# A change to a kernel

A Trainium2 kernel in raw Bass. Each change is traced through the code before it is run; then its result is given, and at the end why.

## The inputs

The reference program's inputs, by name, type and shape:

~~~text
dense_ctx: float32 [512, 16]
ids: int32 [512, 40]
tbl_0: float32 [12500, 32]
tbl_1: float32 [12500, 32]
tbl_2: float32 [1250, 32]
tbl_3: float32 [12500, 32]
tbl_4: float32 [125000, 32]
tbl_5: float32 [12500, 32]
tbl_6: float32 [12500, 32]
tbl_7: float32 [1000, 32]
tbl_8: float32 [1250, 32]
tbl_9: float32 [1000, 32]
tbl_10: float32 [1250, 32]
tbl_11: float32 [1250, 32]
tbl_12: float32 [125000, 32]
tbl_13: float32 [12500, 32]
tbl_14: float32 [12500, 32]
tbl_15: float32 [1000, 32]
tbl_16: float32 [1250, 32]
tbl_17: float32 [1000, 32]
tbl_18: float32 [1000, 32]
tbl_19: float32 [1000, 32]
tbl_20: float32 [12500, 32]
tbl_21: float32 [1000, 32]
tbl_22: float32 [1000, 32]
tbl_23: float32 [1250, 32]
tbl_24: float32 [12500, 32]
tbl_25: float32 [1000, 32]
tbl_26: float32 [1000, 32]
tbl_27: float32 [1250, 32]
tbl_28: float32 [1250, 32]
tbl_29: float32 [1000, 32]
tbl_30: float32 [125000, 32]
tbl_31: float32 [125000, 32]
tbl_32: float32 [12500, 32]
tbl_33: float32 [1000, 32]
tbl_34: float32 [12500, 32]
tbl_35: float32 [1000, 32]
tbl_36: float32 [125000, 32]
tbl_37: float32 [125000, 32]
tbl_38: float32 [1000, 32]
tbl_39: float32 [1000, 32]
W_top1: float32 [416, 512]
b_top1: float32 [512]
W_top2: float32 [512, 256]
b_top2: float32 [256]
W_top3: float32 [256, 1]
L0_rec_wq0: float32 [1, 40, 32]
L0_rec_wk0: float32 [1, 40, 32]
L0_rec_wv0: float32 [1, 40, 32]
L0_rec_cw0: float32 [1, 1600, 200]
L0_rec_wq1: float32 [1, 200, 32]
L0_rec_wk1: float32 [1, 40, 32]
L0_rec_wv1: float32 [1, 40, 32]
L0_rec_cw1: float32 [1, 8000, 200]
~~~

## The kernel

This version passes the check below.

~~~python
from contextlib import ExitStack
import concourse.bass as bass
from concourse import mybir
F32 = mybir.dt.float32
BF16 = mybir.dt.bfloat16
I32 = mybir.dt.int32
ALU = mybir.AluOpType
ACT = mybir.ActivationFunctionType
AX = mybir.AxisListType
P = 128
B = 512
F = 40
K = 32
J = 200
G = J
CH = B // P
Q = 4
STEPS = P // Q
KH = 2
KL = K // KH
F8 = 8
FG = F // F8
U = Q * KH
NPAIR = KH * FG * Q // 2
GRP = KH * FG
C0 = F * F
CT = (C0 + P - 1) // P
XG = 4
XGS = [range(0, 4), range(4, 7), range(7, 10), range(10, CT)]
TG = len(XGS)
GT = 3
GP = (G + GT - 1) // GT
R1 = GT * F
NRND = (FG + 1) // 2
TERMS = 8
A_OF = [0, 1, 2, 0, 1, 0]
T_OF = [0, 0, 0, 1, 1, 2, 3, 4]
NT = 5
H1 = 512
H2 = 256
DD = 16
ZC = [(0, 0, P), (1, P, J - P)]
BANKS = 2
CW = {"a": 0, "q": 1, "v": 2, "a1": 3, "v1": 4}
KA = 3
KB = 5
KD = 2
KPREP = 16
SEG = STEPS // 2
PEEL = 4
KPL = 4
PIECE = 17
def dlrm_cin_tower(nc, dense_t, ids, tables, w_k, wq1_t, cw0, cw1, w1, b1, w2, b2, w3,
                   ident_c, zsel_c, rsel_c, diag_c, f8sel_c, onesq_c, y):
    scr_t = nc.dram_tensor("scr_t", (2, P, NT, G), BF16, kind="Internal").ap()
    scr_a = nc.dram_tensor("scr_a", (P, 3, SEG * F), BF16, kind="Internal").ap()
    scr_v = nc.dram_tensor("scr_v", (P, F * SEG), F32, kind="Internal").ap()
    scr_s = nc.dram_tensor("scr_s", (CH, R1, P, GP), F32, kind="Internal").ap()
    with ExitStack() as ctx:
        z0_t = ctx.enter_context(nc.sbuf_tensor("z0_t", [P, 2, B], F32))
        z1_t = ctx.enter_context(nc.sbuf_tensor("z1_t", [P, 2, B], F32))
        cin_pipeline(nc, ids, tables, w_k, wq1_t, cw0, ident_c, zsel_c, rsel_c, diag_c, f8sel_c, onesq_c,
                     scr_t, scr_a, scr_v, scr_s, z0_t)
        dense_layers(nc, dense_t, cw1, w1, b1, w2, b2, w3, ident_c, scr_s, z0_t, z1_t, y)
def cin_pipeline(nc, ids, tables, w_k, wq1_t, cw0, ident_c, zsel_c, rsel_c, diag_c, f8sel_c, onesq_c,
                 scr_t, scr_a, scr_v, scr_s, z0_t):
    with ExitStack() as ctx:
        def sb(name, shape, dt=F32):
            return ctx.enter_context(nc.sbuf_tensor(name, shape, dt))
        def psum(name):
            return ctx.enter_context(nc.psum_tensor(name, [P, 512], F32))
        def sem(name):
            return ctx.enter_context(nc.semaphore(name))
        ident = sb("ident", [P, P])
        zsel = sb("zsel", [P, KH, K])
        rsel = sb("rsel", [P, U, P])
        diag = sb("diag", [P, KL, F8], BF16)
        f8sel = sb("f8sel", [P, F8])
        onesq = sb("onesq", [P, Q])
        wk = sb("wk", [P, 5, F])
        wq1 = sb("wq1", [P, G])
        cw0_sb = sb("cw0_sb", [P, CT, J])
        ids_sb = sb("ids_sb", [P, F], I32)
        emb = sb("emb", [P, F * K])
        a0 = sb("a0", [P, STEPS, F])
        q0 = sb("q0", [P, STEPS, F])
        v0 = sb("v0", [P, STEPS, F])
        m0 = sb("m0", [P, STEPS, F])
        ext = sb("ext", [P, 4, STEPS])
        a_terms = sb("a_terms", [P, U, STEPS, F], BF16)
        vrow = sb("vrow", [P, 2, U * FG, SEG])
        emb_k = sb("emb_k", [P, F, STEPS])
        a1_f = sb("a1_f", [P, SEG, F])
        m_tmp = sb("m_tmp", [P, SEG, F])
        v1_k = sb("v1_k", [P, F, SEG])
        a_split = sb("a_split", [P, 3, SEG, F], BF16)
        prob = [sb(f"prob{i}", [P, F, F]) for i in range(2)]
        zr0 = sb("zr0", [P, 2, F])
        xt = sb("xt", [P, 2, XG * P])
        out0 = sb("out0", [P, J])
        t_f = sb("t_f", [P, G])
        t_d = sb("t_d", [P, G])
        m_u = sb("m_u", [P, G])
        m_f = sb("m_f", [P, G])
        t_split = sb("t_split", [P, NT, G], BF16)
        t_rows = [sb(f"t_rows{i}", [P, U, G], BF16) for i in range(2)]
        a_diag = sb("a_diag", [P, KH, Q, FG, KL * F8], BF16)
        ex = [sb(f"ex{i}", [P, GRP, Q, G]) for i in range(2)]
        rz = sb("rz", [P, G])
        vst = [sb(f"vst{i}", [P, U * FG, F8]) for i in range(2)]
        s_st = sb("s_st", [P, GT, FG, GP])
        ps_phi = [psum(f"ps_phi{i}") for i in range(BANKS)]
        ps_z = psum("ps_z")
        ps_r = [psum(f"ps_r{i}") for i in range(2)]
        ps_s = psum("ps_s")
        ps_x = psum("ps_x")
        ps_o = psum("ps_o")
        consts_in = sem("consts_in")
        cleared = sem("cleared")
        ids_in = sem("ids_in")
        emb_in = sem("emb_in")
        prep_seq = sem("prep_seq")
        a_out = sem("a_out")
        a_in = sem("a_in")
        v_out = sem("v_out")
        v_in = sem("v_in")
        emb_taken = sem("emb_taken")
        logit_seq = sem("logit_seq")
        x_ready = sem("x_ready")
        a_seq = sem("a_seq")
        l0_exp = sem("l0_exp")
        xt_ps = sem("xt_ps")
        xt_sb = sem("xt_sb")
        main_done = sem("main_done")
        out0_ready = sem("out0_ready")
        z0_ps = sem("z0_ps")
        z0_sb = sem("z0_sb")
        b_seq = sem("b_seq")
        split_seq = sem("split_seq")
        t_out = sem("t_out")
        t_in = [sem(f"t_in{i}") for i in range(2)]
        diag_ready = sem("diag_ready")
        phi_ready = sem("phi_ready")
        ex_ready = sem("ex_ready")
        z_ready = sem("z_ready")
        rz_ready = sem("rz_ready")
        rrep_ready = sem("rrep_ready")
        norm_done = sem("norm_done")
        vst_ready = sem("vst_ready")
        s_ps = sem("s_ps")
        s_sb = sem("s_sb")
        s_out = sem("s_out")
        pool_turn = sem("pool_turn")
        sp_turn = sem("sp_turn")
        block = ctx.enter_context(nc.Block())
        def pipeline(eng, tick, extra=None):
            def segment(c, h):
                for s in range(PEEL):
                    tick(c, h, SEG * h + s - 3, (s + 1) % 2)
                    if extra:
                        extra(c, h, s)
                with eng.Fori(0, (SEG - PEEL) // 2) as it:
                    tick(c, h, it * 2 + (SEG * h + PEEL - 3), 1)
                    tick(c, h, it * 2 + (SEG * h + PEEL - 2), 0)
            segment(0, 0)
            segment(0, 1)
            with eng.Fori(1, CH) as c:
                segment(c, 0)
                segment(c, 1)
            for t in range(STEPS - 3, STEPS + 1):
                tick(CH - 1, 1, t, t % 2)
        def on(c, b):
            return not (isinstance(c, int) and isinstance(b, int)) or 0 <= c * STEPS + b < B // Q
        def early(c, b, n):
            return isinstance(c, int) and isinstance(b, int) and c * STEPS + b < n
        def after(c, b, per, more):
            return chunks(c, STEPS * per, b * per + more)
        def chunks(c, per, more=0):
            return c * per + (more + 1)
        def start_at_one(eng, *sems):
            for s in sems:
                eng.sem_inc(s, 1)
        def at(b):
            return bass.ds(b % STEPS if isinstance(b, int) else b, 1)
        def chunk_of(c, b):
            return c - 1 if isinstance(b, int) and b < 0 else c
        def prepared(c, b, per):
            return chunks(c, 2 * per, (b // SEG + 1) * per)
        def half_of(b, h):
            if isinstance(b, int):
                return b % STEPS // SEG, bass.ds(b % SEG, 1)
            return h, bass.ds(b - SEG * h, 1)
        @block.sync
        def _(sp):
            start_at_one(sp, a_out, v_out, a_in, v_in, t_out, t_in[0], t_in[1], s_out)
            for q in range(Q):
                sp.dma_start(wk[K * q:K * q + K], w_k).then_inc(consts_in, 16)
                sp.dma_start(wq1[K * q:K * q + K], wq1_t).then_inc(consts_in, 16)
            for dst, src in ((ident, ident_c), (zsel, zsel_c), (rsel, rsel_c), (diag, diag_c), (f8sel, f8sel_c),
                             (onesq, onesq_c), (cw0_sb, cw0)):
                sp.dma_start(dst[:], src).then_inc(consts_in, 16)
            def store_prepared(c, h):
                half = chunks(c, 2 * 16, (h + 1) * 16)
                sp.wait_ge(prep_seq, chunks(c, 2 * KPREP, (h + 1) * KPREP))
                sp.dma_start(scr_a, a_split[:].rearrange("p t s f -> p t (s f)")).then_inc(a_out, 16)
                sp.dma_start(scr_v, v1_k[:].rearrange("p f s -> p (f s)")).then_inc(v_out, 16)
                sp.wait_ge(a_out, half)
                sp.sem_inc(sp_turn, 1)
                if not early(c, h, 2):
                    sp.wait_ge(diag_ready, after(c, SEG * (h - 1), KD, 0))
                    sp.sem_inc(sp_turn, 1)
                    sp.wait_ge(vst_ready, after(c, SEG * (h - 1), 1, 0))
                    sp.sem_inc(sp_turn, 1)
                for m, a in enumerate(A_OF):
                    sp.dma_start(a_terms[KL * m:KL * m + KL, :, SEG * h:SEG * h + SEG].rearrange("k u s f -> k u (s f)"),
                                 scr_a[:, a].rearrange("(u k) n -> k u n", k=KL)).then_inc(a_in, 16)
                sp.wait_ge(v_out, half)
                sp.dma_start(vrow[:, h].rearrange("p (u n) s -> p u (n s)", u=U),
                             scr_v.rearrange("(u k) (e n) -> (k e) u n", u=U, e=F8)).then_inc(v_in, 16)
            def next_half(c, h, s):
                if s == PEEL - 1:
                    store_prepared(*((c, 1) if h == 0 else (c + 1, 0)))
            def tick(c, h, t, par):
                b = t - 1
                if on(c, b):
                    sp.wait_ge(s_sb, after(c, b, NRND, NRND))
                    sp.sem_inc(sp_turn, 1)
                    for q in range(Q):
                        src = s_st[K * q:K * q + F8].rearrange("e t g n -> e (t g) n")
                        row = b % STEPS + K * q if isinstance(b, int) else b + K * q
                        dst = scr_s[bass.ds(chunk_of(c, b), 1), :, bass.ds(row, 1)]
                        dst = dst.rearrange("o (x e) b g -> e (o x) (b g)", e=F8)
                        sp.dma_start(dst, src).then_inc(s_out, 16)
                b = t + 2
                if on(c, b):
                    sp.wait_ge(b_seq, after(c, b, KB, KB))
                    sp.sem_inc(sp_turn, 1)
                    sp.wait_ge(split_seq, after(c, b, KPL, KPL))
                    sp.dma_start(scr_t[par], t_split[:]).then_inc(t_out, 16)
                    sp.wait_ge(t_out, after(c, b, 16, 16))
                    sp.sem_inc(sp_turn, 1)
                    if not early(c, b, 2):
                        sp.wait_ge(phi_ready, after(c, b, NPAIR, -NPAIR))
                        sp.sem_inc(sp_turn, 1)
                    for m, s in enumerate(T_OF):
                        sp.dma_start(t_rows[par][KL * m:KL * m + KL],
                                     scr_t[par, :, s].rearrange("(u k) g -> k u g", k=KL)).then_inc(t_in[par], 16)
            store_prepared(0, 0)
            pipeline(sp, tick, next_half)
            sp.wait_ge(s_out, CH * STEPS * 16 * Q + 1)
        @block.gpsimd
        def _(pool):
            start_at_one(pool, logit_seq, x_ready, vst_ready, split_seq)
            pool.wait_ge(consts_in, 16 * 15)
            def gather(c, fields):
                if fields[0] == 0:
                    pool.dma_start(ids_sb[:], ids[bass.ds(c, 1)].rearrange("o p f -> (o p) f")).then_inc(ids_in, 16)
                    pool.wait_ge(ids_in, c * 16 + 16)
                    pool.wait_ge(emb_taken, chunks(c, 1))
                    pool.sem_inc(pool_turn, 1)
                for f in fields:
                    nc.gpsimd.indirect_dma_start(
                        out=emb[:, f * K:f * K + K], out_offset=None, in_=tables[f],
                        in_offset=bass.IndirectOffsetOnAxis(ap=ids_sb[:, f:f + 1], axis=0)).then_inc(emb_in, 16)
            def next_rows(c, h, s):
                n = F // PEEL
                if h == 0:
                    gather(c + 1, range(n * s, n * s + n))
            def tick(c, h, t, par):
                n, l, a = t, t + 2, t + 3
                x = prob[1 - par]
                if on(c, a):
                    if not early(c, a, 2):
                        pool.wait_ge(xt_ps, after(c, a, TG, -TG))
                    if isinstance(a, int):
                        pool.wait_ge(prep_seq, prepared(c, a, KPREP))
                    nc.gpsimd.tensor_tensor(x[:],
                                            a0[:, at(a)].rearrange("p o f -> p (o f)").unsqueeze(2).to_broadcast([P, F, F]),
                                            q0[:, at(a)].to_broadcast([P, F, F]),
                                            ALU.mult).then_inc(logit_seq, 1)
                    pool.wait_ge(logit_seq, after(c, a, 2, 1))
                    nc.gpsimd.tensor_tensor(x[:], x[:], m0[:, at(a)].to_broadcast([P, F, F]),
                                            ALU.subtract).then_inc(logit_seq, 1)
                if on(c, n):
                    if not early(c, n, 2):
                        pool.wait_ge(s_ps, after(c, n, NRND, -NRND))
                    if isinstance(n, int):
                        pool.wait_ge(v_in, prepared(c, n, 16))
                    hn, bn = half_of(n, h)
                    nc.gpsimd.tensor_tensor(vst[par][:],
                                            vrow[:, hn, :, bn].to_broadcast([P, U * FG, F8]),
                                            f8sel[:].unsqueeze(1).to_broadcast([P, U * FG, F8]),
                                            ALU.mult).then_inc(vst_ready, 1)
                if on(c, l):
                    pool.wait_ge(b_seq, after(c, l, KB, 1))
                    pool.wait_ge(t_out, after(c, l, 16, 0))
                    pool.sem_inc(pool_turn, 1)
                    nc.gpsimd.tensor_copy(t_split[:, 0], t_f[:]).then_inc(split_seq, 1)
                    pool.wait_ge(split_seq, after(c, l, KPL, 1))
                    nc.gpsimd.tensor_tensor(t_d[:], t_f[:], t_split[:, 0], ALU.subtract).then_inc(split_seq, 1)
                    pool.wait_ge(split_seq, after(c, l, KPL, 2))
                    pool.sem_inc(pool_turn, 1)
                    nc.gpsimd.tensor_copy(t_split[:, 1], t_d[:]).then_inc(split_seq, 1)
                    pool.wait_ge(split_seq, after(c, l, KPL, 3))
                    nc.gpsimd.tensor_tensor(t_split[:, 2], t_d[:], t_split[:, 1], ALU.subtract).then_inc(split_seq, 1)
                if on(c, a):
                    pool.wait_ge(a_seq, after(c, a, KA, KA))
                    nc.gpsimd.tensor_tensor(x[:], x[:],
                                            v0[:, at(a)].rearrange("p o f -> p (o f)").unsqueeze(2).to_broadcast([P, F, F]),
                                            ALU.mult).then_inc(x_ready, 1)
            gather(0, range(F))
            pipeline(pool, tick, next_rows)
            pool.wait_ge(emb_in, (CH + 1) * 16 * F)
        @block.vector
        def _(dve):
            start_at_one(dve, prep_seq, emb_taken, a_seq, b_seq, diag_ready, rz_ready, norm_done)
            dve.memset(a_terms[6 * KL:P].rearrange("p u s f -> p (u s f)"), -1.0).then_inc(cleared, 1)
            dve.memset(ps_s[:], 0.0).then_inc(cleared, 1)
            dve.memset(ps_o[:], 0.0).then_inc(cleared, 1)
            dve.wait_ge(consts_in, 16 * 15)
            def prepare(c, h, part):
                done = [(0, 5, 9, 14)[part]]
                def then(ins):
                    done[0] += 1
                    ins.then_inc(prep_seq, 1)
                def prior():
                    dve.wait_ge(prep_seq, chunks(c, 2 * KPREP, h * KPREP + done[0]))
                def w(name):
                    return wk[:, CW[name]].unsqueeze(1).to_broadcast([P, SEG, F])
                here = slice(SEG * h, SEG * h + SEG)
                a_h, q_h, v_h, m_h = (x[:, here] for x in (a0, q0, v0, m0))
                hi0, lo0, hi1, lo1 = (ext[:, i, here] for i in range(4))
                def over_fields(x):
                    return x.unsqueeze(2).to_broadcast([P, SEG, F])
                if part == 0:
                    if h == 0:
                        dve.wait_ge(emb_in, c * (16 * F) + 16 * F)
                        nc.vector.transpose(emb_k[:].rearrange("p f s -> p (f s)"), emb[:]).then_inc(emb_taken, 1)
                        dve.wait_ge(emb_taken, chunks(c, 1, 1))
                    if not early(c, h, 2):
                        dve.wait_ge(x_ready, after(c, SEG * (h - 1), 1, 0))
                    if not early(c, h, 1):
                        dve.wait_ge(a_out, chunks(c, 2 * 16, h * 16))
                        dve.wait_ge(v_out, chunks(c, 2 * 16, h * 16))
                    rows = emb_k[:, :, here]
                    by_step = rows.rearrange("p f s -> p s f")
                    then(nc.vector.tensor_tensor(a_h, by_step, w("a"), ALU.mult))
                    then(nc.vector.tensor_tensor(q_h, by_step, w("q"), ALU.mult))
                    then(nc.vector.tensor_tensor(v_h, by_step, w("v"), ALU.mult))
                    then(nc.vector.tensor_tensor(a1_f[:], by_step, w("a1"), ALU.mult))
                    then(nc.vector.tensor_tensor(v1_k[:], rows, wk[:, CW["v1"]].unsqueeze(2).to_broadcast([P, F, SEG]),
                                                 ALU.mult))
                if part == 1:
                    prior()
                    then(nc.vector.tensor_reduce(hi0, a_h, AX.X, ALU.max))
                    then(nc.vector.tensor_reduce(lo0, a_h, AX.X, ALU.min))
                    then(nc.vector.tensor_reduce(hi1, a1_f[:], AX.X, ALU.max))
                    then(nc.vector.tensor_reduce(lo1, a1_f[:], AX.X, ALU.min))
                if part == 2:
                    prior()
                    then(nc.vector.tensor_tensor(m_tmp[:], q_h, over_fields(hi0), ALU.mult))
                    then(nc.vector.tensor_tensor(m_h, q_h, over_fields(lo0), ALU.mult))
                    then(nc.vector.tensor_copy(split(0), by_group(a1_f[:])))
                    prior()
                    then(nc.vector.tensor_tensor(m_h, m_h, m_tmp[:], ALU.max))
                    then(nc.vector.tensor_tensor(by_group(a1_f[:]), by_group(a1_f[:]), split(0), ALU.subtract))
                if part == 3:
                    prior()
                    then(nc.vector.tensor_copy(split(1), by_group(a1_f[:])))
                    prior()
                    then(nc.vector.tensor_tensor(split(2), by_group(a1_f[:]), split(1), ALU.subtract))
            def by_group(x):
                return x.rearrange("p s (e g) -> p s g e", e=F8)
            def split(i):
                return a_split[:, i].rearrange("p s (g e) -> p s g e", e=F8)
            def next_half(c, h, s):
                prepare(*((c, 1) if h == 0 else (c + 1, 0)), s)
            def make_diag(c, b, kh):
                if isinstance(b, int):
                    dve.wait_ge(a_in, prepared(c, b, 16 * len(A_OF)))
                if not early(c, b, 1):
                    dve.wait_ge(phi_ready, after(c, b, NPAIR, -NPAIR + NPAIR // KH * (kh + 1)))
                mask = diag[:].unsqueeze(1).to_broadcast([P, FG, KL, F8])
                for q in range(Q):
                    src = a_terms[:, q * KH + kh, at(b)].rearrange("p o (g e) -> p (o g) e", e=F8)
                    last = nc.vector.tensor_tensor(a_diag[:, kh, q].rearrange("p g (k e) -> p g k e", e=F8), mask,
                                                   src.unsqueeze(2).to_broadcast([P, FG, KL, F8]), ALU.mult)
                last.then_inc(diag_ready, 1)
            def tick(c, h, t, par):
                n, m, a, l, d = t, t - 1, t + 3, t + 2, t + 1
                x = prob[1 - par]
                def normalise(r):
                    if on(c, m):
                        kh, qh = divmod(r, 2)
                        dve.wait_ge(rrep_ready, after(c, m, 4, r + 1))
                        e = ex[1 - par][:, kh * FG:kh * FG + FG, 2 * qh:2 * qh + 2, :].rearrange("p g q n -> p g (q n)")
                        nc.vector.tensor_tensor(e, e, ps_r[r % 2][:, 0:2 * G].unsqueeze(1).to_broadcast([P, FG, 2 * G]),
                                                ALU.mult).then_inc(norm_done, 1)
                if on(c, m):
                    dve.wait_ge(z_ready, after(c, m, 1, 1))
                    dve.wait_ge(rrep_ready, after(c, m, 4, 0))
                    nc.vector.reciprocal(rz[:], ps_z[:, 0:G]).then_inc(rz_ready, 1)
                normalise(0)
                normalise(1)
                if on(c, n):
                    make_diag(c, n, 1)
                normalise(2)
                normalise(3)
                if on(c, l):
                    dve.wait_ge(out0_ready, after(c, l, 1, 1))
                    dve.wait_ge(split_seq, after(c, l, KPL, 0))
                    nc.vector.tensor_tensor(t_f[:], out0[:], wq1[:], ALU.mult).then_inc(b_seq, 1)
                if on(c, a):
                    dve.wait_ge(l0_exp, after(c, a, 1, 1))
                    nc.vector.tensor_reduce(zr0[:, 0], x[:].rearrange("p f g -> p g f"), AX.X, ALU.add).then_inc(a_seq, 1)
                if on(c, l):
                    dve.wait_ge(b_seq, after(c, l, KB, 1))
                    nc.vector.tensor_scalar(m_u[:], t_f[:], ext[:, 2, at(l)], None, ALU.mult).then_inc(b_seq, 1)
                if on(c, a):
                    dve.wait_ge(a_seq, after(c, a, KA, 1))
                    nc.vector.reciprocal(zr0[:, 1], zr0[:, 0]).then_inc(a_seq, 1)
                if on(c, l):
                    dve.wait_ge(b_seq, after(c, l, KB, 2))
                    nc.vector.scalar_tensor_tensor(out=m_f[:], in0=t_f[:], scalar=ext[:, 3, at(l)], in1=m_u[:],
                                                   op0=ALU.mult, op1=ALU.max).then_inc(b_seq, 1)
                if on(c, a):
                    dve.wait_ge(a_seq, after(c, a, KA, 2))
                    nc.vector.tensor_tensor(x[:], x[:], zr0[:, 1].unsqueeze(1).to_broadcast([P, F, F]),
                                            ALU.mult).then_inc(a_seq, 1)
                if on(c, l):
                    dve.wait_ge(b_seq, after(c, l, KB, 3))
                    dve.wait_ge(t_out, after(c, l, 16, 0))
                    nc.vector.tensor_copy(t_split[:, 3], m_f[:]).then_inc(b_seq, 1)
                if on(c, d):
                    make_diag(c, d, 0)
                if on(c, l):
                    dve.wait_ge(b_seq, after(c, l, KB, 4))
                    nc.vector.tensor_tensor(t_split[:, 4], m_f[:], t_split[:, 3], ALU.subtract).then_inc(b_seq, 1)
            dve.wait_ge(cleared, 3)
            for part in range(4):
                prepare(0, 0, part)
            pipeline(dve, tick, next_half)
        @block.scalar
        def _(act):
            start_at_one(act, l0_exp, xt_sb, out0_ready, z0_sb, ex_ready, s_sb)
            act.wait_ge(cleared, 3)
            def tick(c, h, t, par):
                n, m, a, l = t, t - 1, t + 3, t + 2
                def sums(rnd):
                    w = min(2, FG - 2 * rnd)
                    act.wait_ge(s_ps, after(c, m, NRND, rnd + 1))
                    if rnd == 0:
                        act.wait_ge(s_out, after(c, m, 16 * Q, 0))
                    nc.scalar.copy(s_st[:].rearrange("p t g n -> p g t n")[:, 2 * rnd:2 * rnd + w],
                                   ps_s[:].rearrange("p (g x) -> p g x", g=2)[:, 0:w, 0:GT * GP]
                                   .rearrange("p g (t n) -> p g t n", t=GT)).then_inc(s_sb, 1)
                for j in range(GRP):
                    if on(c, n):
                        for p in (2 * j, 2 * j + 1):
                            if p == 0 and not early(c, n, 2):
                                act.wait_ge(s_ps, after(c, n, NRND, -NRND))
                            act.wait_ge(phi_ready, after(c, n, NPAIR, p + 1))
                            qh = p % 2
                            nc.scalar.activation(
                                ex[par][:, j, 2 * qh:2 * qh + 2, :].rearrange("p q g -> p (q g)"),
                                ps_phi[p % BANKS][:, 0:2 * G], ACT.Exp).then_inc(ex_ready, 1)
                    if on(c, l) and j < TG:
                        act.wait_ge(xt_ps, after(c, l, TG, j + 1))
                        if not (early(c, l, 1) and j < 2):
                            act.wait_ge(main_done, after(c, l, TG, j - 1))
                        cols = P * (len(XGS[j]) - (j == TG - 1))
                        ins = nc.scalar.copy(xt[:, j % 2, 0:cols], ps_x[:, 0:cols])
                        if j == TG - 1:
                            rows = C0 - (CT - 1) * P
                            ins = nc.scalar.copy(xt[0:rows, j % 2, cols:cols + P], ps_x[0:rows, cols:cols + P])
                        ins.then_inc(xt_sb, 1)
                    if on(c, a) and j == 3:
                        act.wait_ge(logit_seq, after(c, a, 2, 2))
                        x = prob[1 - par][:].rearrange("p f g -> p (f g)")
                        nc.scalar.activation(x, x, ACT.Exp).then_inc(l0_exp, 1)
                    if on(c, l) and j == 5:
                        act.wait_ge(main_done, after(c, l, TG, TG))
                        act.wait_ge(z0_ps, after(c, l, 1, 0))
                        act.wait_ge(b_seq, after(c, l, KB, 0))
                        nc.scalar.copy(out0[:], ps_o[:, 0:J]).then_inc(out0_ready, 1)
                    if on(c, l) and j == 8:
                        act.wait_ge(z0_ps, after(c, l, 1, 1))
                        dst = z0_t[:].rearrange("p h (c q s) -> p h c q s", c=CH, q=Q)
                        dst = dst[:, :, bass.ds(chunk_of(c, l), 1), :, at(l)].rearrange("p h o q s -> p h (o q s)")
                        nc.scalar.copy(dst, ps_o[:, 256:256 + 2 * Q].rearrange("p (h q) -> p h q", h=2)).then_inc(z0_sb, 1)
                    if on(c, m) and j in (7, 9):
                        sums((j - 7) // 2)
                if on(c, m):
                    sums(2)
            pipeline(act, tick)
        @block.tensor
        def _(pe):
            start_at_one(pe, xt_ps, main_done, z0_ps, phi_ready, z_ready, rrep_ready, s_ps)
            pe.wait_ge(consts_in, 16 * 15)
            pe.wait_ge(cleared, 3)
            def tick(c, h, t, par):
                n, m, l = t, t - 1, t + 2
                def logits(p):
                    j, qh = divmod(p, 2)
                    kh, fg = divmod(j, FG)
                    if p == 0:
                        half = 16 * TERMS // 2
                        pe.wait_ge(t_in[par], after(c, n, half, 2 * half - half * par))
                    if qh == 0 and fg == 0:
                        pe.wait_ge(diag_ready, after(c, n, 2, kh + 1))
                    last = p - BANKS if p >= BANKS else max(x for x in range(NPAIR) if x % BANKS == p) - NPAIR
                    if last >= 0 or not early(c, n, 1):
                        pe.wait_ge(ex_ready, after(c, n, NPAIR, last + 1))
                    for i in range(2):
                        q = 2 * qh + i
                        mm = nc.tensor.matmul(ps_phi[p % BANKS][:, i * G:i * G + G], a_diag[:, kh, q, fg, :],
                                              t_rows[par][:, q * KH + kh, :], start=True, stop=True)
                    mm.then_inc(phi_ready, 1)
                def sum_f(j):
                    pe.wait_ge(ex_ready, after(c, n, NPAIR, 2 * j + 2))
                    if j == 0:
                        pe.wait_ge(rz_ready, after(c, n, 1, 0))
                    for q in range(Q):
                        mm = nc.tensor.matmul(ps_z[K * q:K * q + K, 0:G], zsel[:, j // FG, :], ex[par][:, j, q, :],
                                              start=(j == 0), stop=(j == GRP - 1))
                    if j == GRP - 1:
                        mm.then_inc(z_ready, 1)
                def spread(r):
                    kh, qh = divmod(r, 2)
                    if r == 0:
                        pe.wait_ge(rz_ready, after(c, m, 1, 1))
                    pe.wait_ge(norm_done, after(c, m, 4, max(r - 1, 0)))
                    for i in range(2):
                        mm = nc.tensor.matmul(ps_r[r % 2][:, i * G:i * G + G], rsel[:, (2 * qh + i) * KH + kh, :], rz[:],
                                              start=True, stop=True)
                    mm.then_inc(rrep_ready, 1)
                def sum_k(rnd):
                    if rnd == 0:
                        pe.wait_ge(norm_done, after(c, m, 4, 4))
                        pe.wait_ge(vst_ready, after(c, m, 1, 1))
                    pe.wait_ge(s_sb, after(c, m, NRND, rnd))
                    for fg in range(2 * rnd, min(2 * rnd + 2, FG)):
                        for kh in range(KH):
                            for q in range(Q):
                                mm = nc.tensor.matmul(
                                    ps_s[K * q:K * q + F8, 256 * (fg % 2):256 * (fg % 2) + G],
                                    vst[1 - par][:, (q * KH + kh) * FG + fg, :], ex[1 - par][:, kh * FG + fg, q, :],
                                    start=(kh == 0), stop=(kh == KH - 1))
                    mm.then_inc(s_ps, 1)
                def turn(g):
                    if g == 0:
                        pe.wait_ge(x_ready, after(c, l, 1, 1))
                    pe.wait_ge(xt_sb, after(c, l, TG, g))
                    x = prob[par][:].rearrange("p f g -> p (f g)")
                    for i, ct in enumerate(XGS[g]):
                        w = min(P, C0 - ct * P)
                        mm = nc.tensor.transpose(ps_x[0:w, i * P:i * P + P], x[:, ct * P:ct * P + w], ident[:])
                    mm.then_inc(xt_ps, 1)
                def layer1(g):
                    pe.wait_ge(xt_sb, after(c, l, TG, g + 1))
                    if g == 0:
                        pe.wait_ge(z0_sb, after(c, l, 1, 0))
                    for i, ct in enumerate(XGS[g]):
                        w = min(P, C0 - ct * P)
                        mm = nc.tensor.matmul(ps_o[:, 0:J], xt[0:w, g % 2, i * P:i * P + P], cw0_sb[0:w, ct, :],
                                              start=(ct == 0), stop=(ct == CT - 1))
                    mm.then_inc(main_done, 1)
                for j in range(GRP):
                    if on(c, n):
                        logits(2 * j)
                        logits(2 * j + 1)
                        if j:
                            sum_f(j - 1)
                    if on(c, l):
                        if j < TG:
                            turn(j)
                        if 1 <= j <= TG:
                            layer1(j - 1)
                    if on(c, m) and j < 4:
                        spread(j)
                    if on(c, l):
                        if j == 7:
                            pe.wait_ge(out0_ready, after(c, l, 1, 1))
                            for h, j0, w in ZC:
                                mm = nc.tensor.matmul(ps_o[0:w, 256 + Q * h:256 + Q * h + Q], out0[:, j0:j0 + w],
                                                      onesq[:], start=True, stop=True)
                            mm.then_inc(z0_ps, 1)
                    if on(c, m) and j in (6, 8):
                        sum_k((j - 6) // 2)
                if on(c, n):
                    sum_f(GRP - 1)
                if on(c, m):
                    sum_k(2)
            pipeline(pe, tick)
def dense_layers(nc, dense_t, cw1, w1, b1, w2, b2, w3, ident_c, scr_s, z0_t, z1_t, y):
    n1, n2 = H1 // P, H2 // P
    z_rows = [(0, z0_t, 0, P), (1, z0_t, 1, J - P), (2, z1_t, 0, P), (3, z1_t, 1, J - P)]
    n_w = 9
    with ExitStack() as ctx:
        def sb(name, shape, dt=F32):
            return ctx.enter_context(nc.sbuf_tensor(name, shape, dt))
        def psum(name):
            return ctx.enter_context(nc.psum_tensor(name, [P, 512], F32))
        def sem(name):
            return ctx.enter_context(nc.semaphore(name))
        cw1_sb = sb("cw1_sb", [R1, GP, J])
        s_rows = [sb(f"s_rows{i}", [R1, P, GP]) for i in range(2)]
        w1_sb = sb("w1_sb", [P, 5, H1])
        w2_sb = sb("w2_sb", [P, n1, H2])
        w3_sb = sb("w3_sb", [P, n2])
        b1_sb = sb("b1_sb", [P, n1])
        b2_sb = sb("b2_sb", [P, n2])
        dense_sb = sb("dense_sb", [DD, B])
        ident = sb("ident2", [P, P])
        z1_b = sb("z1_b", [P, J])
        h1 = sb("h1", [P, n1, B])
        h2 = sb("h2", [P, n2, B])
        y_sb = sb("y_sb", [1, B])
        ps_z1 = psum("ps_z1")
        ps_t = psum("ps_t")
        ps_h = [psum(f"ps_h{i}") for i in range(4)]
        cw1_in = [sem(f"cw1_in{i}") for i in range((GP + PIECE - 1) // PIECE)]
        srow_in = [sem(f"srow_in{i}") for i in range(2)]
        weights_in = sem("weights_in")
        z1_ps = sem("z1_ps")
        z1_sb = sem("z1_sb")
        z1t_ps = sem("z1t_ps")
        z1t_sb = sem("z1t_sb")
        h_ps = sem("h_ps")
        h_sb = sem("h_sb")
        y_out = sem("y_out")
        block = ctx.enter_context(nc.Block())
        @block.sync
        def _(sp):
            sp.dma_start(s_rows[0][:], scr_s[0]).then_inc(srow_in[0], 16)
            for g in range(0, GP, PIECE):
                w = min(PIECE, GP - g)
                sp.dma_start(cw1_sb[:, g:g + w], cw1[:, g:g + w]).then_inc(cw1_in[g // PIECE], 16)
            sp.dma_start(s_rows[1][:], scr_s[1]).then_inc(srow_in[1], 16)
            sp.dma_start(ident[:], ident_c).then_inc(weights_in, 16)
            for i, r0, rows in ((0, 0, P), (1, P, J - P), (2, J, P), (3, J + P, J - P), (4, 2 * J, DD)):
                sp.dma_start(w1_sb[0:rows, i], w1[r0:r0 + rows]).then_inc(weights_in, 16)
            for dst, src in ((w2_sb, w2), (w3_sb, w3), (b1_sb, b1), (b2_sb, b2), (dense_sb, dense_t)):
                sp.dma_start(dst[:], src).then_inc(weights_in, 16)
            for c in range(2, CH):
                sp.wait_ge(z1_ps, c - 1)
                sp.dma_start(s_rows[c % 2][:], scr_s[c]).then_inc(srow_in[c % 2], 16)
            sp.wait_ge(h_sb, n1 + n2 + 1)
            sp.dma_start(y, y_sb[:]).then_inc(y_out, 16)
            sp.wait_ge(y_out, 16)
        @block.tensor
        def _(pe):
            pe.sem_inc(z1t_ps, 1)
            def turn(c):
                pe.wait_ge(z1_sb, c + 2)
                pe.wait_ge(weights_in, 16 * 11)
                pe.wait_ge(z1t_sb, c + 1)
                for h, j0, w in ZC:
                    mm = nc.tensor.transpose(ps_t[0:w, h * P:h * P + P], z1_b[:, j0:j0 + w], ident[:])
                mm.then_inc(z1t_ps, 1)
            with pe.Fori(0, CH // 2) as pair:
                for i in range(2):
                    c = pair * 2 + i
                    pe.wait_ge(srow_in[i], pair * 16 + 16)
                    pe.wait_ge(z1_sb, c + 1)
                    for g in range(GP):
                        if g % PIECE == 0:
                            pe.wait_ge(cw1_in[g // PIECE], 16)
                        mm = nc.tensor.matmul(ps_z1[:, 0:J], s_rows[i][:, :, g], cw1_sb[:, g, :],
                                              start=(g == 0), stop=(g == GP - 1))
                    mm.then_inc(z1_ps, 1)
                    turn(c)
            pe.wait_ge(z1t_sb, CH + 1)
            for m in range(n1):
                for i, z, h, rows in z_rows:
                    nc.tensor.matmul(ps_h[m % 4][:], w1_sb[0:rows, i, m * P:m * P + P], z[0:rows, h, :],
                                     start=(i == 0), stop=False)
                nc.tensor.matmul(ps_h[m % 4][:], w1_sb[0:DD, 4, m * P:m * P + P], dense_sb[:],
                                 start=False, stop=True).then_inc(h_ps, 1)
            pe.wait_ge(h_sb, n1)
            for m in range(n2):
                for i in range(n1):
                    mm = nc.tensor.matmul(ps_h[m][:], w2_sb[:, i, m * P:m * P + P], h1[:, i, :],
                                          start=(i == 0), stop=(i == n1 - 1))
                mm.then_inc(h_ps, 1)
            pe.wait_ge(h_sb, n1 + n2)
            for m in range(n2):
                mm = nc.tensor.matmul(ps_h[2][0:1, :], w3_sb[:, m:m + 1], h2[:, m, :], start=(m == 0), stop=(m == n2 - 1))
            mm.then_inc(h_ps, 1)
        @block.scalar
        def _(act):
            act.sem_inc(z1_sb, 1)
            act.sem_inc(z1t_sb, 1)
            with act.Fori(0, CH) as c:
                act.wait_ge(z1_ps, c + 1)
                act.wait_ge(z1t_ps, c + 1)
                nc.scalar.copy(z1_b[:], ps_z1[:, 0:J]).then_inc(z1_sb, 1)
                act.wait_ge(z1t_ps, c + 2)
                for h, j0, w in ZC:
                    ins = nc.scalar.copy(z1_t[0:w, h, bass.ds(c * P, P)], ps_t[0:w, h * P:h * P + P])
                ins.then_inc(z1t_sb, 1)
            act.wait_ge(weights_in, 16 * 11)
            for m in range(n1):
                act.wait_ge(h_ps, m + 1)
                nc.scalar.activation(h1[:, m, :], ps_h[m % 4][:], ACT.Relu, bias=b1_sb[:, m:m + 1]).then_inc(h_sb, 1)
            for m in range(n2):
                act.wait_ge(h_ps, n1 + m + 1)
                nc.scalar.activation(h2[:, m, :], ps_h[m][:], ACT.Relu, bias=b2_sb[:, m:m + 1]).then_inc(h_sb, 1)
            act.wait_ge(h_ps, n1 + n2 + 1)
            nc.scalar.copy(y_sb[:], ps_h[2][0:1, :]).then_inc(h_sb, 1)
def kernel(**inputs):
    import ml_dtypes
    import numpy as np
    import concourse.bacc as bacc
    from concourse.bass_utils import run_bass_kernel_spmd
    x = {k: np.asarray(v) for k, v in inputs.items()}
    p = np.arange(P)
    zsel = np.zeros((P, KH, K), np.float32)
    rsel = np.zeros((P, U, P), np.float32)
    for kh in range(KH):
        zsel[p, kh, kh * KL + p // F8] = 1
    for u in range(U):
        rsel[u * KL + p // F8, u, p] = 1
    diag = (p[:, None, None] % KL == np.arange(KL)[None, :, None]) * np.ones((1, 1, F8))
    f8sel = (p[:, None] % F8 == np.arange(F8)[None]) * 1.0
    onesq = (p[:, None] // K == np.arange(Q)[None]) * 1.0
    def rows(name):
        return x["L0_rec_" + name][0].T
    cw0 = np.pad(x["L0_rec_cw0"][0], ((0, CT * P - C0), (0, 0))).reshape(CT, P, J).transpose(1, 0, 2)
    cw1 = np.pad(x["L0_rec_cw1"][0].reshape(F8, FG, G, J), ((0, 0), (0, 0), (0, GT * GP - G), (0, 0)))
    cw1 = cw1.reshape(F8, FG, GT, GP, J).transpose(2, 1, 0, 3, 4).reshape(R1, GP, J)
    arrays = {
        "dense_t": x["dense_ctx"].T, "ids": np.concatenate([x["ids"], x["ids"][:P]]).reshape(CH + 1, P, F),
        "w_k": np.stack([rows("wk0"), rows("wq0"), rows("wv0"), rows("wk1"), rows("wv1")], 1), "wq1_t": rows("wq1"),
        "cw0": cw0, "cw1": cw1, "w1": x["W_top1"], "b1": x["b_top1"].reshape(-1, P).T,
        "w2": x["W_top2"].reshape(-1, P, H2).transpose(1, 0, 2), "b2": x["b_top2"].reshape(-1, P).T,
        "w3": x["W_top3"].reshape(-1, P).T, "ident": np.eye(P, dtype=np.float32), "zsel": zsel, "rsel": rsel,
        "diag": diag.astype(ml_dtypes.bfloat16), "f8sel": f8sel.astype(np.float32), "onesq": onesq.astype(np.float32),
    }
    arrays.update({f"tbl_{f}": x[f"tbl_{f}"] for f in range(F)})
    arrays = {k: np.ascontiguousarray(v) for k, v in arrays.items()}
    nc = bacc.Bacc("TRN2", target_bir_lowering=False, num_devices=1)
    d = {k: nc.dram_tensor("in_" + k, v.shape, mybir.dt.from_np(v.dtype), kind="ExternalInput").ap() for k, v in arrays.items()}
    y = nc.dram_tensor("y", (1, B), F32, kind="ExternalOutput").ap()
    dlrm_cin_tower(nc, d["dense_t"], d["ids"], [d[f"tbl_{f}"] for f in range(F)], d["w_k"], d["wq1_t"], d["cw0"],
                   d["cw1"], d["w1"], d["b1"], d["w2"], d["b2"], d["w3"], d["ident"], d["zsel"], d["rsel"],
                   d["diag"], d["f8sel"], d["onesq"], y)
    r = run_bass_kernel_spmd(nc, [{"in_" + k: v for k, v in arrays.items()}], core_ids=[0])
    return r.results[0]["y"].reshape(B, 1)
~~~

## The check

Each version is built for the chip and then run in the instruction-level simulator with its race detector on. The run must end, and the outputs must be finite and agree with the reference within bounds. A version can fail by a data race, a semaphore race, a deadlock, NaN or inf, wrong values, a read of memory that it has not written, or a refusal by the build. The simulator fills memory that was never written with NaN and refuses most reads of bytes that still belong to an earlier tile.

## Change 1, to the kernel above

~~~diff
--- before.py
+++ after.py
@@ -113,6 +113,7 @@
         ps_z = psum("ps_z")
         ps_r = [psum(f"ps_r{i}") for i in range(2)]
         ps_s = psum("ps_s")
+        ps_sums = [ps_s, ps_r[0], ps_r[1]]
         ps_x = psum("ps_x")
         ps_o = psum("ps_o")
         consts_in = sem("consts_in")
@@ -251,7 +252,6 @@
         @block.gpsimd
         def _(pool):
             start_at_one(pool, logit_seq, x_ready, vst_ready, split_seq)
-            pool.wait_ge(consts_in, 16 * 15)
             def gather(c, fields):
                 if fields[0] == 0:
                     pool.dma_start(ids_sb[:], ids[bass.ds(c, 1)].rearrange("o p f -> (o p) f")).then_inc(ids_in, 16)
@@ -309,13 +309,15 @@
                                             v0[:, at(a)].rearrange("p o f -> p (o f)").unsqueeze(2).to_broadcast([P, F, F]),
                                             ALU.mult).then_inc(x_ready, 1)
             gather(0, range(F))
+            pool.wait_ge(consts_in, 16 * 15)
             pipeline(pool, tick, next_rows)
             pool.wait_ge(emb_in, (CH + 1) * 16 * F)
         @block.vector
         def _(dve):
             start_at_one(dve, prep_seq, emb_taken, a_seq, b_seq, diag_ready, rz_ready, norm_done)
             dve.memset(a_terms[6 * KL:P].rearrange("p u s f -> p (u s f)"), -1.0).then_inc(cleared, 1)
-            dve.memset(ps_s[:], 0.0).then_inc(cleared, 1)
+            for ps in ps_sums:
+                dve.memset(ps[:], 0.0).then_inc(cleared, 1)
             dve.memset(ps_o[:], 0.0).then_inc(cleared, 1)
             dve.wait_ge(consts_in, 16 * 15)
             def prepare(c, h, part):
@@ -436,14 +438,14 @@
                 if on(c, l):
                     dve.wait_ge(b_seq, after(c, l, KB, 4))
                     nc.vector.tensor_tensor(t_split[:, 4], m_f[:], t_split[:, 3], ALU.subtract).then_inc(b_seq, 1)
-            dve.wait_ge(cleared, 3)
+            dve.wait_ge(cleared, 5)
             for part in range(4):
                 prepare(0, 0, part)
             pipeline(dve, tick, next_half)
         @block.scalar
         def _(act):
             start_at_one(act, l0_exp, xt_sb, out0_ready, z0_sb, ex_ready, s_sb)
-            act.wait_ge(cleared, 3)
+            act.wait_ge(cleared, 5)
             def tick(c, h, t, par):
                 n, m, a, l = t, t - 1, t + 3, t + 2
                 def sums(rnd):
@@ -452,7 +454,7 @@
                     if rnd == 0:
                         act.wait_ge(s_out, after(c, m, 16 * Q, 0))
                     nc.scalar.copy(s_st[:].rearrange("p t g n -> p g t n")[:, 2 * rnd:2 * rnd + w],
-                                   ps_s[:].rearrange("p (g x) -> p g x", g=2)[:, 0:w, 0:GT * GP]
+                                   ps_sums[rnd][:].rearrange("p (g x) -> p g x", g=2)[:, 0:w, 0:GT * GP]
                                    .rearrange("p g (t n) -> p g t n", t=GT)).then_inc(s_sb, 1)
                 for j in range(GRP):
                     if on(c, n):
@@ -488,16 +490,17 @@
                         dst = z0_t[:].rearrange("p h (c q s) -> p h c q s", c=CH, q=Q)
                         dst = dst[:, :, bass.ds(chunk_of(c, l), 1), :, at(l)].rearrange("p h o q s -> p h (o q s)")
                         nc.scalar.copy(dst, ps_o[:, 256:256 + 2 * Q].rearrange("p (h q) -> p h q", h=2)).then_inc(z0_sb, 1)
-                    if on(c, m) and j in (7, 9):
-                        sums((j - 7) // 2)
+                    if on(c, m) and j == GRP - 1:
+                        sums(0)
                 if on(c, m):
+                    sums(1)
                     sums(2)
             pipeline(act, tick)
         @block.tensor
         def _(pe):
             start_at_one(pe, xt_ps, main_done, z0_ps, phi_ready, z_ready, rrep_ready, s_ps)
             pe.wait_ge(consts_in, 16 * 15)
-            pe.wait_ge(cleared, 3)
+            pe.wait_ge(cleared, 5)
             def tick(c, h, t, par):
                 n, m, l = t, t - 1, t + 2
                 def logits(p):
@@ -529,24 +532,24 @@
                     kh, qh = divmod(r, 2)
                     if r == 0:
                         pe.wait_ge(rz_ready, after(c, m, 1, 1))
+                        pe.wait_ge(s_sb, after(c, m, NRND, 0))
                     pe.wait_ge(norm_done, after(c, m, 4, max(r - 1, 0)))
                     for i in range(2):
                         mm = nc.tensor.matmul(ps_r[r % 2][:, i * G:i * G + G], rsel[:, (2 * qh + i) * KH + kh, :], rz[:],
                                               start=True, stop=True)
                     mm.then_inc(rrep_ready, 1)
-                def sum_k(rnd):
-                    if rnd == 0:
+                def sum_k(fg):
+                    if fg == 0:
                         pe.wait_ge(norm_done, after(c, m, 4, 4))
                         pe.wait_ge(vst_ready, after(c, m, 1, 1))
-                    pe.wait_ge(s_sb, after(c, m, NRND, rnd))
-                    for fg in range(2 * rnd, min(2 * rnd + 2, FG)):
-                        for kh in range(KH):
-                            for q in range(Q):
-                                mm = nc.tensor.matmul(
-                                    ps_s[K * q:K * q + F8, 256 * (fg % 2):256 * (fg % 2) + G],
-                                    vst[1 - par][:, (q * KH + kh) * FG + fg, :], ex[1 - par][:, kh * FG + fg, q, :],
-                                    start=(kh == 0), stop=(kh == KH - 1))
-                    mm.then_inc(s_ps, 1)
+                    for kh in range(KH):
+                        for q in range(Q):
+                            mm = nc.tensor.matmul(
+                                ps_sums[fg // 2][K * q:K * q + F8, 256 * (fg % 2):256 * (fg % 2) + G],
+                                vst[1 - par][:, (q * KH + kh) * FG + fg, :], ex[1 - par][:, kh * FG + fg, q, :],
+                                start=(kh == 0), stop=(kh == KH - 1))
+                    if fg % 2 or fg == FG - 1:
+                        mm.then_inc(s_ps, 1)
                 def turn(g):
                     if g == 0:
                         pe.wait_ge(x_ready, after(c, l, 1, 1))
@@ -585,12 +588,12 @@
                                 mm = nc.tensor.matmul(ps_o[0:w, 256 + Q * h:256 + Q * h + Q], out0[:, j0:j0 + w],
                                                       onesq[:], start=True, stop=True)
                             mm.then_inc(z0_ps, 1)
-                    if on(c, m) and j in (6, 8):
-                        sum_k((j - 6) // 2)
+                    if on(c, m) and j > GRP - FG:
+                        sum_k(j - (GRP - FG + 1))
                 if on(c, n):
                     sum_f(GRP - 1)
                 if on(c, m):
-                    sum_k(2)
+                    sum_k(FG - 1)
             pipeline(pe, tick)
 def dense_layers(nc, dense_t, cw1, w1, b1, w2, b2, w3, ident_c, scr_s, z0_t, z1_t, y):
     n1, n2 = H1 // P, H2 // P
~~~

### Trace

1. The diff, hunk by hunk.
 - `ps_sums = [ps_s, ps_r[0], ps_r[1]]`: a list over three existing banks, with no allocation.
 - Pool's `pool.wait_ge(consts_in, 16 * 15)` moves from before `gather(0, range(F))` to after it.
 - DVE memsets three banks instead of one; `cleared` waits go from 3 to 5 on DVE, ACT and PE.
 - ACT `sums(rnd)` reads `ps_sums[rnd]`; `sums(0)` moves from j=7 to j=9, and `sums(1)` moves after the loop.
 - `spread(0)` gains `pe.wait_ge(s_sb, after(c, m, NRND, 0))`.
 - `sum_k` takes `fg`, writes `ps_sums[fg // 2]`, loses its per-round `s_sb` wait, and increments `s_ps` on odd fg and on the last.
 - The PE loop calls `sum_k` for j > 5, then `sum_k(FG - 1)`.

2. Counts. FG=5, GRP=10, NRND=3. The condition `j > GRP - FG` gives j=6,7,8,9, so fg = j-6 = 0..3, and fg=4 follows the loop. `s_ps` rises at fg=1, 3 and 4, three per step as before. `fg // 2` gives 0,0,1,1,2, and columns are 256*(fg%2), so the pairs lie at 0..199 and 256..455. ACT's round widths are 2,2,1, which match. Pool's `s_ps` wait for `vst` and ACT's for `ex` still count a full step, and the third increment is on the last matmul that reads them.

3. Does `cleared` reach 5? It gets one from `a_terms`, three from the `ps_sums` loop and one from `ps_o`: 5. All three waiters ask for 5, so no write by PE or read by ACT precedes any memset. A VectorE fp32 memset to PSUM is legal. Closed.

4. Does gather need constants? `gather` uses `ids_sb`, `emb` and `tables`; its waits are `ids_in` 16 and `emb_taken` ≥ 1, the latter met by DVE's starting increment. The transpose that next raises `emb_taken` waits for `emb_in` 640, hence after this gather. The first Pool use of a constant, `f8sel`, lies in `tick`, after the moved wait. The 15 constant DMAs are 8 + 7 on SP and wait for nothing from Pool. Closed.

5. Bank ps_r[0] now has spread(0), spread(2), then fg=2,3. Can sums overwrite replication data that DVE still reads? Step m: `normalise(0..3)` raises `norm_done` four times. `sum_k(0)` waits `after(c, m, 4, 4)`, which for m=0 of chunk 0 is 5, that is the starting 1 plus four. fg=2..4 come later on PE, so both ps_r banks have been read. Closed by that wait.

6. In reverse: can the next step's spread overwrite sums before ACT copies them? For m=0 the new wait is s_sb ≥ 1, the start value. For m=1 it is ≥ 4, after all three copies of step 0. For chunk 2, m=5, it is 2*96+15+1=208, all earlier copies. `spread(1)` follows on PE, so ps_r[1] is covered too. For ps_s, the removed `s_sb` wait in `sum_k` is replaced by this one: `spread(0)` at j=0 precedes `sum_k(0)` at j=6 under the same `on(c, m)`. Closed.

7. Bank collisions inside a step. ACT's `sums(0)` waits s_ps for fg=1 and reads ps_s while PE may write ps_r[0] or ps_r[1]. `sums(1)` waits the second increment, after fg=3, and reads ps_r[0] while fg=4 writes ps_r[1]. `sums(2)` reads ps_r[1] after fg=4. DVE next touches ps_r after `rrep_ready`, which follows the new s_sb wait. No two engines meet on a bank. The Trainium skill says matmuls complete in program order, so an increment on the last of them covers the group.

8. Written bits. The skill states that a starting matmul clears the bits of its bank over the quadrants it writes. For each fg, kh=0 starts on q=0..3, four distinct quadrants, then kh=1 accumulates; only then does the next fg start. PE work between calls is logits, sum_f, transposes and layer1 in other banks, and spread runs only at j<4. No open group is cleared; fg=3 clears fg=2's bits but not its data. Correct values remain.

9. What does ACT read that sums do not write? It reads 201 columns per half (GT*GP = 3*67), on all partitions. Formerly column 200 was zero from the memset. Now column 200 of ps_r[0] and ps_r[1] holds spread output of the second matmul, a 1/Z value; partitions 8..31 of each quadrant hold spread values or zeros. Columns 400..456 not covered by a sum are zero from the memset. Is the leak harmful? SP stores only `K * q:K * q + F8`, so the other partitions never leave. Column 200 becomes t=2, n=66, the padding entry; `cw1` is padded with one zero at that index, so the product is zero if the leak is finite. `rz` is a reciprocal of a sum of exponentials whose logits have the maximum term subtracted by the -1 rows, hence finite. Every byte is initialised by memset or matmul. Closed by the zero padding.

10. Cycle hunt. PE tick t at j=0: logits(0), logits(1), turn(0), then spread(0) waiting for copies of step t-2. Those are ACT's tick t-1 `sums`, which need s_ps from PE tick t-1 and `s_out` for step t-3. That store is issued at the top of SP tick t-2. SP's intervening waits ask for phi of step t-2, finished in PE tick t-2, and DVE's `l` work of the same tick. None depends on PE tick t's spread.

11. Within a tick: ACT at j=9 does exps 18 and 19, then blocks for fg=1, issued by PE at j=7. PE's j=8,9 logits and the final `sum_f(9)` need only exps, all before `sums(0)`. PE's `sum_k(0)` at j=6 needs `norm_done`, whose spreads went out at j<4; DVE's `make_diag(c, n, 1)` between normalises needs phi of step n-1. ACT's j=5 and j=8 items (`main_done`, `z0_ps`) come from PE turns without ACT's sums. The last tick, t=32, has no exps; ACT takes `sums(0)` at j=9, then 1 and 2, and PE still runs fg=0..4. No cycle.

12. SP's store waits s_sb for three copies, whose order 0,1,2 is kept; `s_st` reuse is still guarded by `s_out` at rnd 0. The Block ends before dense_layers reuses PSUM.

13. Forecast: no fault survives. The riskiest new access is PE's spread into ps_r[0] against ACT's copies of the previous sums, closed by `pe.wait_ge(s_sb, after(c, m, NRND, 0))`; next is the non-zero padding column, closed by the zero row of `cw1`. A pass is expected.

Verdict before the run: it passes the check (chance of passing: 91 in 100).

### Result

The version passed the check.

## Why change 1 passed

A near version read memory that it had not written, or went out of bounds:

~~~text
RuntimeError: Attempt to read data for psum tensor ps_r0 (id: 4) accessed memory that's partially uninitialized
~~~

From that version to this one:

~~~diff
--- before.py
+++ after.py
@@ -317,5 +317,6 @@
             start_at_one(dve, prep_seq, emb_taken, a_seq, b_seq, diag_ready, rz_ready, norm_done)
             dve.memset(a_terms[6 * KL:P].rearrange("p u s f -> p (u s f)"), -1.0).then_inc(cleared, 1)
-            dve.memset(ps_s[:], 0.0).then_inc(cleared, 1)
+            for ps in ps_sums:
+                dve.memset(ps[:], 0.0).then_inc(cleared, 1)
             dve.memset(ps_o[:], 0.0).then_inc(cleared, 1)
             dve.wait_ge(consts_in, 16 * 15)
@@ -438,5 +439,5 @@
                     dve.wait_ge(b_seq, after(c, l, KB, 4))
                     nc.vector.tensor_tensor(t_split[:, 4], m_f[:], t_split[:, 3], ALU.subtract).then_inc(b_seq, 1)
-            dve.wait_ge(cleared, 3)
+            dve.wait_ge(cleared, 5)
             for part in range(4):
                 prepare(0, 0, part)
@@ -445,5 +446,5 @@
         def _(act):
             start_at_one(act, l0_exp, xt_sb, out0_ready, z0_sb, ex_ready, s_sb)
-            act.wait_ge(cleared, 3)
+            act.wait_ge(cleared, 5)
             def tick(c, h, t, par):
                 n, m, a, l = t, t - 1, t + 3, t + 2
@@ -500,5 +501,5 @@
             start_at_one(pe, xt_ps, main_done, z0_ps, phi_ready, z_ready, rrep_ready, s_ps)
             pe.wait_ge(consts_in, 16 * 15)
-            pe.wait_ge(cleared, 3)
+            pe.wait_ge(cleared, 5)
             def tick(c, h, t, par):
                 n, m, l = t, t - 1, t + 2
~~~

The new risk is what ACT copies out of the replication banks. `ps_sums[rnd][:]` is read on all partitions, over columns `0:GT * GP` (201) of each half. In `ps_r[0]` that means columns 0..200 and 256..456. `spread` fills only columns 0..399. The sums fill `K * q:K * q + F8` up to column 455. So columns 400..455 on each quadrant's partitions 8..31, and column 456 everywhere, are written by nobody but `for ps in ps_sums: dve.memset(ps[:], 0.0)`.

Of the three banks in `ps_sums`, the near version clears `ps_s` alone, and its message names `ps_r0` as partially uninitialized, which fits `sums(1)`. ACT's copy reads `ps_r[1]` only in columns 0..200, which `spread` already covers. The old kernel's `sums` read only `ps_s`, which its own memset cleared. The `cleared` waits rise to 5 so that PE and ACT follow all five memsets.

The rule is the checker's: a PSUM read must have been written. On a chip (not run), column 456 on the eight stored partitions of each quadrant would reach `scr_s` and meet a zero row of `cw1`; that is harmless unless the stale word is NaN or inf.

Reuse of the banks is kept by `pe.wait_ge(s_sb, after(c, m, NRND, 0))` and by `norm_done`.

The trace in hindsight. The forecast was right. Step 9 decided it, with step 3: it named the memset as the source of columns 400..456 left uncovered, exactly what the near version lacks.

Step 10 is false in "SP's intervening waits ask for phi of step t-2, finished in PE tick t-2". The store heads SP tick t-2, so the phi wait before it belongs to tick t-3, where b is t-1 and `after(c, b, NPAIR, -NPAIR)` asks for phi through step t-3. That is earlier, so the absence of a cycle stands. Step 10 also left out the waits of `store_prepared`, which can lie between those ticks. Step 8's list of PE work between calls leaves out the `onesq` matmuls at j=7; they write `ps_o`, another bank, so its conclusion stands.

The pass settles the doubts about deadlock and bank reuse for the simulator only.

To carry over. When a full-partition copy is redirected to a bank that had another use, list the exact columns and partitions each writer covers there, and check that an initialising write, counted in the waits, covers the rest.
